# A change to a kernel

A Trainium2 kernel in Tile for eight cores. Each change is traced through the code before it is run; then its result is given, and at the end why.

## The inputs

From the reference program:

~~~python
kernel_name = 'mk_xattn_ffn_d1_seqx_r4_ec5ece'
~~~

The reference program's inputs, by name, type and shape, before any split over the cores:

~~~text
x: bfloat16 [8, 512, 256]
ctx_1024: bfloat16 [8, 1601, 256]
L0_xattn_Wq: bfloat16 [256, 256]
L0_xattn_bq: bfloat16 [256]
L0_xattn_Wk: bfloat16 [256, 256]
L0_xattn_bk: bfloat16 [256]
L0_xattn_Wv: bfloat16 [256, 256]
L0_xattn_bv: bfloat16 [256]
L0_xattn_Wo: bfloat16 [256, 256]
L0_xattn_bo: bfloat16 [256]
L0_ffn_w_gate: bfloat16 [704, 256]
L0_ffn_w_up: bfloat16 [704, 256]
L0_ffn_w_down: bfloat16 [256, 704]
~~~

## The kernel

This version passes the check below. Lines that stand in the diff are not repeated here, as marked.

~~~python
# ... lines 1 to 3 stand in the diff
F32 = mybir.dt.float32
BF = mybir.dt.bfloat16
I32 = mybir.dt.int32
ALU = mybir.AluOpType
ACTF = mybir.ActivationFunctionType
AX = mybir.AxisListType
ALL = ("core_a", "core_b", "hbm")
B, S, D, SK, H, HD, FI = 8, 512, 256, 1601, 16, 16, 704
NT = 13
HORD = (0, 2, 4, 6, 1, 3, 5, 7)
GROUPS = [list(range(8))]
BIG = float(2**22)
SHRINK = 1.0 + 2.0**-20
def input_shard_spec():
    return {
        "x": (ALL, None, None),
        "ctx_1024": (ALL, None, None),
        "L0_ffn_w_gate": (ALL, None),
        "L0_ffn_w_up": (ALL, None),
        "L0_ffn_w_down": (ALL, None),
# ... lines 24 to 171 stand in the diff
        with tc.collective(replica_groups=GROUPS, shared_outs=[wall[:]], sems=1) as cc:
            inc = cc.remote_dma_broadcast_einops(wall[:], wq_s[:], remote_sem=cc.sems[0], repeat="R p f -> S p R f")
            cc.wait_inc(cc.sems[0], inc, acquire=[wall[:]])
        wd = dp.tile([3, 8, 128, 176], BF, name="wd")
# ... lines 176 to 339 stand in the diff
~~~

## The check

Each version is built for the chip and then run in the instruction-level simulator with its race detector on. The run must end, and the outputs must be finite and agree with the reference within bounds. A version can fail by a data race, a semaphore race, a deadlock, NaN or inf, wrong values, a read of memory that it has not written, or a refusal by the build. The simulator fills memory that was never written with NaN and refuses most reads of bytes that still belong to an earlier tile. Tile gives a tile its slot at its first write; tiles of one tag take their slots in the order in which the code first writes them, while other ready work may be reordered; a deadlock over slots is found when the kernel is built.

## Change 1, to the kernel above

~~~diff
--- before.py
+++ after.py
@@ -1,3 +1,4 @@
+from contextlib import ExitStack
 import concourse.bass as bass
 from concourse import mybir
 from concourse.masks import make_identity
@@ -24,148 +25,191 @@
     }
 def kernel(tc, ins, outs):
     nc = tc.nc
+    ET = mybir.EngineType
+    with tc.sbuf_pool(name="const", bufs=1) as cp, tc.sbuf_pool(
+        name="work", bufs=3
+    ) as wp, tc.sbuf_pool(name="pt", bufs=5) as ptp, tc.psum_pool(
+        name="psM", bufs=1
+    ) as psM, tc.tile_pool(
+        name="dr", bufs=1, space=bass.MemoryType.DRAM
+    ) as dp:
+        with tc.manual_schedule(engines={ET.PE, ET.Activation, ET.DVE, ET.Pool}):
+            _kernel(tc, nc, ins, outs, cp, wp, ptp, psM, dp)
+def _kernel(tc, nc, ins, outs, cp, wp, ptp, psM, dp):
     x_d, ctx_d, out_d = ins["x"], ins["ctx_1024"], outs[0]
     V, A, G, T = nc.vector, nc.scalar, nc.gpsimd, nc.tensor
-    with tc.sbuf_pool(name="const", bufs=1) as cp, tc.sbuf_pool(
-        name="work", bufs=2
-    ) as wp, tc.sbuf_pool(name="pt", bufs=6) as ptp, tc.psum_pool(
-        name="psS", bufs=2
-    ) as psS, tc.psum_pool(name="psM", bufs=1) as psM, tc.tile_pool(
-        name="dr", bufs=1, space=bass.MemoryType.DRAM
-    ) as dp:
-        xs = cp.tile([128, 4, D], BF, name="xs")
-        nc.sync.dma_start(out=xs[:], in_=x_d[0].rearrange("(t p) d -> p t d", p=128))
-        wnat = {}
-        for i, k in enumerate(("Wq", "Wk", "Wv", "Wo")):
-            w = cp.tile([128, 2, D], BF, name="n" + k)
-            A.dma_start(out=w[:], in_=ins["L0_xattn_" + k][:, :].rearrange("(b p) d -> p b d", p=128))
-            wnat[k] = w
-        cx = cp.tile([128, 12, D], BF, name="cx")
-        cxl = cp.tile([65, D], BF, name="cxl")
-        csrc = ctx_d[0, 0:1536].rearrange("(p t) d -> p t d", t=12)
-        for i in range(3):
-            nc.sync.dma_start(out=cx[:, 4 * i : 4 * i + 4], in_=csrc[:, 4 * i : 4 * i + 4])
-        nc.sync.dma_start(out=cxl[:], in_=ctx_d[0, 1536:1601])
-        bcol = cp.tile([128, 4, 2], BF, name="bcol")
-        for i, k in enumerate(("bq", "bk", "bv")):
-            A.dma_start(out=bcol[:, i], in_=ins["L0_xattn_" + k][:].rearrange("(b p) -> p b", p=128), allow_slow_non_contiguous=True)
-        bo_b = cp.tile([128, D], BF, name="bo_b")
-        A.dma_start(out=bo_b[:], in_=ins["L0_xattn_bo"][:].unsqueeze(0).to_broadcast([128, D]))
-        wsh = cp.tile([128, 3, 11, 16], BF, name="wsh")
-        for i, k in enumerate(("w_gate", "w_up", "w_down")):
-            A.dma_start(
-                out=wsh[:, i],
-                in_=ins["L0_ffn_" + k][:, :].flatten().rearrange("(p n c) -> p n c", p=128, c=16),
+    xs = cp.tile([128, 4, D], BF, name="xs")
+    xsrc = x_d[0].rearrange("(t p) d -> p t d", p=128)
+    wnat = {k: cp.tile([128, 2, D], BF, name="n" + k) for k in ("Wq", "Wk", "Wv", "Wo")}
+    cx = cp.tile([128, 12, D], BF, name="cx")
+    cxl = cp.tile([65, D], BF, name="cxl")
+    csrc = ctx_d[0, 0:1536].rearrange("(p t) d -> p t d", t=12)
+    bcol = cp.tile([128, 4, 2], BF, name="bcol")
+    bo_b = cp.tile([128, D], BF, name="bo_b")
+    wsh = cp.tile([128, 3, 11, 16], BF, name="wsh")
+    def wload(eng, k):
+        eng.dma_start(out=wnat[k][:], in_=ins["L0_xattn_" + k][:, :].rearrange("(b p) d -> p b d", p=128))
+    def bload(i, k):
+        nc.sync.dma_start(
+            out=bcol[:, i], in_=ins["L0_xattn_" + k][:].rearrange("(b p) -> p b", p=128), allow_slow_non_contiguous=True
+        )
+    nc.sync.dma_start(out=xs[:, 0:2], in_=xsrc[:, 0:2])
+    wload(A, "Wq")
+    nc.sync.dma_start(out=cx[:, 0:4], in_=csrc[:, 0:4])
+    wload(A, "Wk")
+    bload(0, "bq")
+    bload(1, "bk")
+    wload(nc.sync, "Wv")
+    nc.sync.dma_start(out=cx[:, 4:8], in_=csrc[:, 4:8])
+    nc.sync.dma_start(out=cx[:, 8:12], in_=csrc[:, 8:12])
+    nc.sync.dma_start(out=cxl[:], in_=ctx_d[0, 1536:1601])
+    nc.sync.dma_start(out=xs[:, 2:4], in_=xsrc[:, 2:4])
+    for i, k in enumerate(("w_gate", "w_up", "w_down")):
+        nc.sync.dma_start(
+            out=wsh[:, i], in_=ins["L0_ffn_" + k][:, :].flatten().rearrange("(p n c) -> p n c", p=128, c=16)
+        )
+    wload(nc.sync, "Wo")
+    bload(2, "bv")
+    nc.sync.dma_start(out=bo_b[:], in_=ins["L0_xattn_bo"][:].unsqueeze(0).to_broadcast([128, D]))
+    warm = cp.tile([128, 1], F32, name="warm")
+    mhalf = cp.tile([128, 4], F32, name="mhalf")
+    G.memset(mhalf[:], -0.5)
+    A.activation(out=warm[:], in_=mhalf[:, 0:1], func=ACTF.Exp)
+    ident = cp.tile([128, 128], BF, name="ident")
+    make_identity(nc, ident[:])
+    pi = cp.tile([128, 1], I32, name="pi")
+    G.iota(pi[:], pattern=[[0, 1]], base=0, channel_multiplier=1)
+    vaug = cp.tile([128, NT, H, HD + 1], BF, name="vaug")
+    G.memset(vaug[:, :, :, HD : HD + 1], 1.0)
+    V.tensor_scalar(out=pi[:], in0=pi[:], scalar1=16, scalar2=4, op0=ALU.bitwise_and, op1=ALU.logical_shift_right)
+    msk = cp.tile([128, 2], F32, name="msk")
+    V.tensor_copy(out=msk[:, 1:2], in_=pi[:])
+    V.tensor_scalar(out=msk[:, 0:1], in0=msk[:, 1:2], scalar1=-1.0, scalar2=1.0, op0=ALU.mult, op1=ALU.add)
+    bcf = cp.tile([128, 2, 2], F32, name="bcf")
+    bqm = cp.tile([128, 2, 2], F32, name="bqm")
+    def rstd(mv, n):
+        ve = wp.tile([128, 2], F32, name="ve", tag="ve")
+        r = wp.tile([128, 2], F32, name="rs", tag="rs")
+        G.tensor_scalar(out=ve[:, :n], in0=mv[:, :n, 1], scalar1=1e-5, scalar2=1.0, op0=ALU.add, op1=ALU.mult)
+        G.tensor_tensor(out=r[:, :n], in0=ve[:, :n], in1=mhalf[:, :n], op=ALU.pow)
+        return r
+    xn = cp.tile([128, 4, D], BF, name="xn")
+    def ln1(t0):
+        st = wp.tile([128, 2, 6], F32, name="st", tag="st")
+        mv = wp.tile([128, 2, 2], F32, name="mv", tag="mv")
+        for t in range(2):
+            V.bn_stats(out=st[:, t], in_=xs[:, t0 + t])
+        for t in range(2):
+            V.bn_aggr(out=mv[:, t], in_=st[:, t])
+        r1 = rstd(mv, 2)
+        yield
+        for t in range(2):
+            V.tensor_scalar(
+                out=xn[:, t0 + t], in0=xs[:, t0 + t], scalar1=mv[:, t, 0:1], scalar2=r1[:, t : t + 1], op0=ALU.subtract, op1=ALU.mult
             )
-        ident = cp.tile([128, 128], BF, name="ident")
-        make_identity(nc, ident[:])
-        pi = cp.tile([128, 1], I32, name="pi")
-        G.iota(pi[:], pattern=[[0, 1]], base=0, channel_multiplier=1)
-        V.tensor_scalar(out=pi[:], in0=pi[:], scalar1=16, scalar2=4, op0=ALU.bitwise_and, op1=ALU.logical_shift_right)
-        msk = cp.tile([128, 2], F32, name="msk")
-        V.tensor_copy(out=msk[:, 1:2], in_=pi[:])
-        V.tensor_scalar(out=msk[:, 0:1], in0=msk[:, 1:2], scalar1=-1.0, scalar2=1.0, op0=ALU.mult, op1=ALU.add)
-        bcf = cp.tile([128, 3, 2], F32, name="bcf")
-        V.tensor_copy(out=bcf[:], in_=bcol[:, 0:3])
-        mhalf = cp.tile([128, 4], F32, name="mhalf")
-        G.memset(mhalf[:], -0.5)
-        vaug = cp.tile([128, NT, H, HD + 1], BF, name="vaug")
-        G.memset(vaug[:], 1.0)
-        def rstd(mv, n):
-            ve = wp.tile([128, 4], F32, name="ve", tag="ve")
-            r = wp.tile([128, 4], F32, name="rs", tag="rs")
-            G.tensor_scalar(out=ve[:, :n], in0=mv[:, :n, 1], scalar1=1e-5, scalar2=1.0, op0=ALU.add, op1=ALU.mult)
-            G.tensor_tensor(out=r[:, :n], in0=ve[:, :n], in1=mhalf[:, :n], op=ALU.pow)
-            return r
-        st = wp.tile([128, 4, 6], F32, name="st", tag="st")
-        mv = wp.tile([128, 4, 2], F32, name="mv", tag="mv")
-        for t in range(4):
-            V.bn_stats(out=st[:, t], in_=xs[:, t])
-            V.bn_aggr(out=mv[:, t], in_=st[:, t])
-        r1 = rstd(mv, 4)
-        xn = cp.tile([128, 4, D], BF, name="xn")
-        for t in range(4):
-            V.tensor_scalar(out=xn[:, t], in0=xs[:, t], scalar1=mv[:, t, 0:1], scalar2=r1[:, t : t + 1], op0=ALU.subtract, op1=ALU.mult)
-        wT = {}
-        def wtrans(k):
-            ps = psS.tile([128, 2, 256], BF, name="wtp", tag="S")
-            w = cp.tile([128, 2, D], BF, name="T" + k)
-            for ki in range(2):
-                for ob in range(2):
-                    T.transpose(out=ps[:, ki, ob * 128 : ob * 128 + 128], in_=wnat[k][:, ob, ki * 128 : ki * 128 + 128], identity=ident[:])
-            V.tensor_copy(out=w[:], in_=ps[:])
-            wT[k] = w
-        wtrans("Wq")
-        xnT = cp.tile([128, 2, S], BF, name="xnT")
-        ps = psS.tile([128, 2, S], BF, name="xtp", tag="S")
-        for ki in range(2):
-            for t in range(4):
-                T.transpose(out=ps[:, ki, t * 128 : t * 128 + 128], in_=xn[:, t, ki * 128 : ki * 128 + 128], identity=ident[:])
-        V.tensor_copy(out=xnT[:], in_=ps[:])
-        qz = cp.tile([128, 2, 2, S], BF, name="qz")
-        ps = psS.tile([128, 2, S], F32, name="qps", tag="S")
-        for b in range(2):
-            for ki in range(2):
-                T.matmul(ps[:, b], lhsT=wT["Wq"][:, ki, b * 128 : b * 128 + 128], rhs=xnT[:, ki], start=ki == 0, stop=ki == 1)
-            for par in range(2):
-                V.tensor_scalar(out=qz[:, b, par], in0=ps[:, b], scalar1=bcf[:, 0, b : b + 1], scalar2=msk[:, par : par + 1], op0=ALU.add, op1=ALU.mult)
-        wtrans("Wk")
-        wtrans("Wv")
-        cT = cp.tile([128, 2, SK], BF, name="cT")
-        kT = cp.tile([128, 2, SK], BF, name="kT")
-        def ctx_chunk(c):
-            n = 512 if c < 3 else 65
-            o = c * 512
-            ps = psS.tile([128, 2, 512], BF, name="ctp", tag="S")
+    def act_copy(out, in_):
+        A.activation(out=out, in_=in_, func=ACTF.Copy)
+    def dve_copy(out, in_):
+        V.tensor_copy(out=out, in_=in_)
+    wT = {k: cp.tile([128, 2, D], BF, name="T" + k) for k in wnat}
+    xnT = cp.tile([128, 2, S], BF, name="xnT")
+    qz = cp.tile([128, 2, 2, S], BF, name="qz")
+    cT = cp.tile([128, 2, SK], BF, name="cT")
+    kT = cp.tile([128, 2, SK], BF, name="kT")
+    def m_tile(shape, dt, name):
+        return psM.tile(shape, dt, name=name, tag="m")
+    def wtrans(k, pt, copy):
+        ps = pt([128, 2, 256], BF, "wtp")
+        for ki in range(2):
+            for ob in range(2):
+                T.transpose(out=ps[:, ki, ob * 128 : ob * 128 + 128], in_=wnat[k][:, ob, ki * 128 : ki * 128 + 128], identity=ident[:])
+        copy(wT[k][:], ps[:])
+    def xtrans(t0, pt, copy):
+        ps = pt([128, 2, 256], BF, "xtp")
+        for ki in range(2):
+            for t in range(2):
+                T.transpose(out=ps[:, ki, t * 128 : t * 128 + 128], in_=xn[:, t0 + t, ki * 128 : ki * 128 + 128], identity=ident[:])
+        copy(xnT[:, :, t0 * 128 : t0 * 128 + 256], ps[:])
+    def qproj(b, q0, pt, split):
+        ps = pt([128, 256], F32, "qps")
+        for ki in range(2):
+            T.matmul(ps[:], lhsT=wT["Wq"][:, ki, b * 128 : b * 128 + 128], rhs=xnT[:, ki, q0 : q0 + 256], start=ki == 0, stop=ki == 1)
+        V.tensor_scalar(out=qz[:, b, 0, q0 : q0 + 256], in0=ps[:], scalar1=bcf[:, 0, b : b + 1], scalar2=msk[:, 0:1], op0=ALU.add, op1=ALU.mult)
+        if split:
+            A.activation(out=qz[:, b, 1, q0 : q0 + 256], in_=ps[:], func=ACTF.Identity, scale=msk[:, 1:2], bias=bqm[:, b, 1:2])
+        else:
+            V.tensor_scalar(out=qz[:, b, 1, q0 : q0 + 256], in0=ps[:], scalar1=bcf[:, 0, b : b + 1], scalar2=msk[:, 1:2], op0=ALU.add, op1=ALU.mult)
+    def ctrans(c, pt, copies):
+        n = 512 if c < 3 else 65
+        o = c * 512
+        ps = pt([128, 2, 512], BF, "ctp")
+        for ki in range(2):
             for j in range(4 if c < 3 else 1):
                 src = cx[:, 4 * c + j] if c < 3 else cxl[:]
                 m = 128 if c < 3 else 65
-                for ki in range(2):
-                    T.transpose(out=ps[:, ki, j * 128 : j * 128 + m], in_=src[:, ki * 128 : ki * 128 + 128], identity=ident[:m, :m])
-            V.tensor_copy(out=cT[:, :, o : o + n], in_=ps[:, :, :n])
-            ps = psS.tile([128, 2, 512], F32, name="kps", tag="S")
-            for b in range(2):
-                for ki in range(2):
-                    T.matmul(ps[:, b, :n], lhsT=wT["Wk"][:, ki, b * 128 : b * 128 + 128], rhs=cT[:, ki, o : o + n], start=ki == 0, stop=ki == 1)
-                V.tensor_scalar(out=kT[:, b, o : o + n], in0=ps[:, b, :n], scalar1=bcf[:, 1, b : b + 1], scalar2=None, op0=ALU.add)
-            for j in range(0, 4 if c < 3 else 1, 2):
-                ps = psS.tile([128, 2, H, HD], F32, name="vps", tag="S")
-                nj = 2 if c < 3 else 1
-                m = 128 if c < 3 else 65
-                for jj in range(nj):
-                    kk = o + (j + jj) * 128
-                    for ki in range(2):
-                        T.matmul(ps[:m, jj], lhsT=cT[:, ki, kk : kk + m], rhs=wT["Wv"][:, ki], start=ki == 0, stop=ki == 1)
-                t0 = 4 * c + j
-                V.tensor_copy(out=vaug[:m, t0 : t0 + nj, :, :HD], in_=ps[:m, :nj])
-        for c in range(4):
-            ctx_chunk(c)
-        wtrans("Wo")
-        ps = psM.tile([128, D], F32, name="crow", tag="m")
-        for ki in range(2):
-            T.matmul(ps[:], lhsT=bcol[:, 2, ki : ki + 1].to_broadcast([128, 128]), rhs=wT["Wo"][:, ki], start=ki == 0, stop=ki == 1)
-        crow = cp.tile([128, D], F32, name="crow_sb")
-        V.tensor_tensor(out=crow[:], in0=ps[:], in1=bo_b[:], op=ALU.add)
-        xr = cp.tile([128, 4, D], F32, name="xr")
-        for t in range(4):
-            G.tensor_tensor(out=xr[:, t], in0=xs[:, t], in1=crow[:], op=ALU.add)
-        def quant(src, dst, nb, floor, tag):
-            P = 128
-            am = wp.tile([P, nb], F32, name="am", tag="am" + tag)
-            sc = wp.tile([P, nb], F32, name="sc", tag="sc" + tag)
-            rs = wp.tile([P, nb], F32, name="rq", tag="rq" + tag)
-            t = wp.tile([P, nb, 16], F32, name="qt", tag="qt" + tag)
-            M = wp.tile([P, nb, 16], F32, name="qM", tag="qM" + tag)
-            V.tensor_reduce(out=am[:], in_=src, axis=AX.X, op=ALU.max, apply_absolute_value=True)
-            V.tensor_scalar(out=sc[:], in0=am[:], scalar1=1.0 / 6.0, scalar2=floor, op0=ALU.mult, op1=ALU.max)
-            V.tensor_scalar(out=rs[:], in0=sc[:], scalar1=SHRINK, scalar2=None, op0=ALU.mult)
-            V.reciprocal(out=rs[:], in_=rs[:])
-            V.tensor_tensor(out=t[:], in0=src, in1=rs[:].unsqueeze(2).to_broadcast([P, nb, 16]), op=ALU.mult)
-            V.tensor_scalar(out=M[:].bitcast(I32), in0=t[:].bitcast(I32), scalar1=0x7FFFFFFF, scalar2=None, op0=ALU.bitwise_and)
-            V.tensor_scalar(out=M[:], in0=M[:], scalar1=1.0, scalar2=BIG, op0=ALU.max, op1=ALU.mult)
-            V.tensor_tensor(out=t[:], in0=t[:], in1=M[:], op=ALU.add)
-            V.tensor_tensor(out=t[:], in0=t[:], in1=M[:], op=ALU.subtract)
-            V.tensor_tensor(out=dst, in0=t[:], in1=sc[:].unsqueeze(2).to_broadcast([P, nb, 16]), op=ALU.mult)
+                T.transpose(out=ps[:, ki, j * 128 : j * 128 + m], in_=src[:, ki * 128 : ki * 128 + 128], identity=ident[:m, :m])
+        if len(copies) == 1:
+            copies[0](cT[:, :, o : o + n], ps[:, :, :n])
+        else:
+            for ki in range(2):
+                copies[ki](cT[:, ki, o : o + n], ps[:, ki, :n])
+    def kproj(c, b, pt, act):
+        n = 512 if c < 3 else 65
+        o = c * 512
+        ps = pt([128, 512], F32, "kps")
+        for ki in range(2):
+            T.matmul(ps[:, :n], lhsT=wT["Wk"][:, ki, b * 128 : b * 128 + 128], rhs=cT[:, ki, o : o + n], start=ki == 0, stop=ki == 1)
+        if act:
+            A.activation(out=kT[:, b, o : o + n], in_=ps[:, :n], func=ACTF.Identity, bias=bcf[:, 1, b : b + 1])
+        else:
+            V.tensor_scalar(out=kT[:, b, o : o + n], in0=ps[:, :n], scalar1=bcf[:, 1, b : b + 1], scalar2=None, op0=ALU.add)
+    def vproj(t0, pt, copy):
+        nj, m = (2, 128) if t0 < 12 else (1, 65)
+        ps = pt([128, 2, H, HD], F32, "vps")
+        for j in range(nj):
+            kk = (t0 + j) * 128
+            for ki in range(2):
+                T.matmul(ps[:m, j], lhsT=cT[:, ki, kk : kk + m], rhs=wT["Wv"][:, ki], start=ki == 0, stop=ki == 1)
+        copy(vaug[:m, t0 : t0 + nj, :, :HD], ps[:m, :nj])
+    with tc.psum_pool(name="psP", bufs=6) as psP:
+        def p_tile(shape, dt, name):
+            return psP.tile(shape, dt, name=name, tag="p")
+        ln = ln1(0)
+        next(ln)
+        wtrans("Wq", p_tile, act_copy)
+        wtrans("Wk", p_tile, act_copy)
+        ctrans(0, p_tile, (act_copy, dve_copy))
+        for _ in ln:
+            pass
+        xtrans(0, p_tile, dve_copy)
+        V.tensor_copy(out=bcf[:], in_=bcol[:, 0:2])
+        V.tensor_tensor(out=bqm[:], in0=bcf[:, 0].unsqueeze(2).to_broadcast([128, 2, 2]), in1=msk[:].unsqueeze(1).to_broadcast([128, 2, 2]), op=ALU.mult)
+        kproj(0, 0, p_tile, True)
+        wtrans("Wv", p_tile, act_copy)
+        qproj(0, 0, p_tile, True)
+    def quant(src, dst, nb, floor, tag, last=False):
+        P = 128
+        am = wp.tile([P, nb], F32, name="am", tag="am" + tag)
+        sc = wp.tile([P, nb], F32, name="sc", tag="sc" + tag)
+        rs = wp.tile([P, nb], F32, name="rq", tag="rq" + tag)
+        t = wp.tile([P, nb, 16], F32, name="qt", tag="qt" + tag)
+        M = wp.tile([P, nb, 16], F32, name="qM", tag="qM" + tag)
+        V.tensor_reduce(out=am[:], in_=src, axis=AX.X, op=ALU.max, apply_absolute_value=True)
+        V.tensor_scalar(out=sc[:], in0=am[:], scalar1=1.0 / 6.0, scalar2=floor, op0=ALU.mult, op1=ALU.max)
+        V.tensor_scalar(out=rs[:], in0=sc[:], scalar1=SHRINK, scalar2=None, op0=ALU.mult)
+        V.reciprocal(out=rs[:], in_=rs[:])
+        V.tensor_tensor(out=t[:], in0=src, in1=rs[:].unsqueeze(2).to_broadcast([P, nb, 16]), op=ALU.mult)
+        V.tensor_scalar(out=M[:].bitcast(I32), in0=t[:].bitcast(I32), scalar1=0x7FFFFFFF, scalar2=None, op0=ALU.bitwise_and)
+        V.tensor_scalar(out=M[:], in0=M[:], scalar1=1.0, scalar2=BIG, op0=ALU.max, op1=ALU.mult)
+        E = V if last else G
+        E.tensor_tensor(out=t[:], in0=t[:], in1=M[:], op=ALU.add)
+        E.tensor_tensor(out=t[:], in0=t[:], in1=M[:], op=ALU.subtract)
+        E.tensor_tensor(out=dst, in0=t[:], in1=sc[:].unsqueeze(2).to_broadcast([P, nb, 16]), op=ALU.mult)
+    gT = cp.tile([128, 2, 2, FI], BF, name="gT")
+    dT = cp.tile([128, 6, D], BF, name="dT")
+    gn = [cp.tile([128, 6, D], BF, name="gn%d" % k) for k in range(2)]
+    dn = cp.tile([128, 2, FI], BF, name="dn")
+    def weights_gather():
         wq_s = cp.tile([128, 528], BF, name="wq_s")
         quant(wsh[:].rearrange("p k n c -> p (k n) c"), wq_s[:].rearrange("p (n c) -> p n c", c=16), 33, 1e-12, "w")
         wall = cp.tile([128, 8, 528], BF, name="wall")
@@ -176,164 +220,272 @@
         for k in range(3):
             nc.sync.dma_start(out=wd[k].rearrange("r p f -> p r f"), in_=wall[:, :, k * 176 : k * 176 + 176])
         wfl = wd[:].rearrange("k r p f -> k (r p f)")
-        gT = cp.tile([128, 2, 2, FI], BF, name="gT")
-        dT = cp.tile([128, 6, D], BF, name="dT")
         for k in range(2):
-            gn = cp.tile([128, 6, D], BF, name="gn%d" % k)
             gsrc = wfl[k].rearrange("(o d) -> o d", d=D)
-            nc.sync.dma_start(out=gn[:, 0:5], in_=gsrc[0:640].rearrange("(t p) d -> p t d", p=128))
-            nc.sync.dma_start(out=gn[0:64, 5], in_=gsrc[640:704])
+            nc.sync.dma_start(out=gn[k][:, 0:5], in_=gsrc[0:640].rearrange("(t p) d -> p t d", p=128))
+            nc.sync.dma_start(out=gn[k][0:64, 5], in_=gsrc[640:704])
+        nc.sync.dma_start(out=dn[:], in_=wfl[2].rearrange("(b p i) -> p b i", b=2, p=128))
+    def gtrans(k, ki):
+        ps = m_tile([128, 768], BF, "gtp")
+        for t in range(6):
+            m = 128 if t < 5 else 64
+            T.transpose(out=ps[:, t * 128 : t * 128 + m], in_=gn[k][:m, t, ki * 128 : ki * 128 + 128], identity=ident[:m, :m])
+        V.tensor_copy(out=gT[:, ki, k], in_=ps[:, :FI])
+    def dtrans(hh):
+        ps = m_tile([128, 3, D], BF, "dtp")
+        for t in range(3):
+            m = 128 if hh * 3 + t < 5 else 64
+            for b in range(2):
+                T.transpose(out=ps[:m, t, b * 128 : b * 128 + 128], in_=dn[:, b, (hh * 3 + t) * 128 : (hh * 3 + t) * 128 + m], identity=ident[:])
+        if hh == 0:
+            V.tensor_copy(out=dT[:, 0:3], in_=ps[:])
+        else:
+            V.tensor_copy(out=dT[:, 3:5], in_=ps[:, 0:2])
+            V.tensor_copy(out=dT[:64, 5], in_=ps[:64, 2])
+    crow = cp.tile([128, D], F32, name="crow_sb")
+    xr = cp.tile([128, 4, D], F32, name="xr")
+    def const_row():
+        ps = m_tile([128, D], F32, "crow")
+        for ki in range(2):
+            T.matmul(ps[:], lhsT=bcol[:, 2, ki : ki + 1].to_broadcast([128, 128]), rhs=wT["Wo"][:, ki], start=ki == 0, stop=ki == 1)
+        V.tensor_tensor(out=crow[:], in0=ps[:], in1=bo_b[:], op=ALU.add)
+        for t in range(4):
+            G.tensor_tensor(out=xr[:, t], in0=xs[:, t], in1=crow[:], op=ALU.add)
+    def rest():
+        mt, dc = m_tile, dve_copy
+        vproj(0, mt, dc)
+        yield
+        vproj(2, mt, dc)
+        yield
+        for c in (1, 2, 3):
+            ctrans(c, mt, (dc,))
+            yield
+            kproj(c, 0, mt, False)
+            yield
+            vproj(4 * c, mt, dc)
+            yield
+            if c < 3:
+                vproj(4 * c + 2, mt, dc)
+                yield
+        qproj(1, 0, mt, False)
+        yield
+        for c in range(4):
+            kproj(c, 1, mt, False)
+            yield
+        weights_gather()
+        yield
+        yield
+        ln = ln1(2)
+        next(ln)
+        yield
+        yield
+        for _ in ln:
+            pass
+        xtrans(2, mt, dc)
+        yield
+        qproj(0, 256, mt, False)
+        yield
+        qproj(1, 256, mt, False)
+        yield
+        wtrans("Wo", mt, dc)
+        yield
+        const_row()
+        yield
+        for k in range(2):
             for ki in range(2):
-                ps = psM.tile([128, 768], BF, name="gtp", tag="m")
-                for t in range(6):
-                    m = 128 if t < 5 else 64
-                    T.transpose(out=ps[:, t * 128 : t * 128 + m], in_=gn[:m, t, ki * 128 : ki * 128 + 128], identity=ident[:m, :m])
-                V.tensor_copy(out=gT[:, ki, k], in_=ps[:, :FI])
-        dn = cp.tile([128, 2, FI], BF, name="dn")
-        nc.sync.dma_start(out=dn[:], in_=wfl[2].rearrange("(b p i) -> p b i", b=2, p=128))
+                gtrans(k, ki)
+                yield
         for hh in range(2):
-            ps = psM.tile([128, 3, D], BF, name="dtp", tag="m")
-            for t in range(3):
-                m = 128 if hh * 3 + t < 5 else 64
-                for b in range(2):
-                    T.transpose(out=ps[:m, t, b * 128 : b * 128 + 128], in_=dn[:, b, (hh * 3 + t) * 128 : (hh * 3 + t) * 128 + m], identity=ident[:])
-            if hh == 0:
-                V.tensor_copy(out=dT[:, 0:3], in_=ps[:])
-            else:
-                V.tensor_copy(out=dT[:, 3:5], in_=ps[:, 0:2])
-                V.tensor_copy(out=dT[:64, 5], in_=ps[:64, 2])
-        def attention(q0, n, O):
-            nq = n // 128
-            per = 512 // n
-            acc = None
-            pending = []
-            def flush():
-                nonlocal acc
-                b, blocks, pt, rows = pending.pop(0)
-                for bi, (h, ts) in enumerate(blocks):
-                    for ti, t in enumerate(ts):
-                        for qt in range(nq):
-                            first = state["first"]
-                            state["first"] = False
-                            T.matmul(
-                                acc[:, qt, h],
-                                lhsT=pt[:rows, bi, ti * n + qt * 128 : ti * n + qt * 128 + 128],
-                                rhs=vaug[:rows, t, b * 8 + h],
-                                start=first,
-                                stop=t == 12,
-                                skip_group_check=True,
-                            )
-            state = {}
-            for b in range(2):
-                groups = []
-                cur = []
-                for hs in (HORD[:4], HORD[4:]):
-                    for t0 in range(0, 12, per):
-                        for h in hs:
-                            cur.append((h, list(range(t0, t0 + per))))
-                            if len(cur) == 3:
-                                groups.append((cur, 128))
-                                cur = []
-                assert not cur
-                tl = [(h, [12]) for h in HORD]
-                groups += [(tl[0:3], 65), (tl[3:6], 65), (tl[6:8], 65)]
-                state["first"] = True
-                acc = psM.tile([128, nq, 8, HD + 1], F32, name="acc", tag="acc")
-                for blocks, rows in groups:
-                    sp = psS.tile([128, 3, 512], F32, name="S", tag="S")
-                    pt = ptp.tile([128, 3, 512], BF, name="P", tag="P")
-                    w = n * len(blocks[0][1])
-                    for bi, (h, ts) in enumerate(blocks):
-                        r = 32 * (h // 2)
-                        for ti, t in enumerate(ts):
-                            T.matmul(
-                                sp[:rows, bi, ti * n : ti * n + n],
-                                lhsT=kT[r : r + 32, b, t * 128 : t * 128 + rows],
-                                rhs=qz[r : r + 32, b, h % 2, q0 : q0 + n],
-                                start=True,
-                                stop=True,
-                                tile_position=(r, 0),
-                            )
-                    nb = len(blocks)
-                    A.activation(out=pt[:rows, :nb, :w], in_=sp[:rows, :nb, :w], func=ACTF.Exp, scale=0.25)
-                    if pending:
-                        flush()
-                    pending.append((b, blocks, pt, rows))
-                flush()
-                rec = wp.tile([128, nq, 8], F32, name="rec", tag="rec")
-                V.reciprocal(out=rec[:], in_=acc[:, :, :, HD])
-                V.tensor_tensor(
-                    out=O[:, :, b * 128 : b * 128 + 128].rearrange("p q (h d) -> p q h d", d=HD),
-                    in0=acc[:, :, :, :HD],
-                    in1=rec[:].unsqueeze(3).to_broadcast([128, nq, 8, HD]),
-                    op=ALU.mult,
-                )
-        def ffn(qt, O, last):
-            def pm(shape, dt, name):
-                if last:
-                    return psS.tile(shape, dt, name=name, tag="S")
-                return psM.tile(shape, dt, name=name, tag="m")
-            def transp(src, nblk, name):
-                ps = pm([128, nblk, 128], BF, name + "p")
-                o = wp.tile([128, nblk, 128], BF, name=name, tag=name)
-                for i in range(nblk):
-                    w = min(128, src.shape[1] - i * 128)
-                    T.transpose(out=ps[:w, i], in_=src[:, i * 128 : i * 128 + w], identity=ident[:])
-                    if w < 128:
-                        V.tensor_copy(out=o[:, :i], in_=ps[:, :i])
-                        V.tensor_copy(out=o[:w, i], in_=ps[:w, i])
-                        return o
-                V.tensor_copy(out=o[:], in_=ps[:])
-                return o
-            oT = transp(O, 2, "oT")
-            ps = pm([128, D], F32, "aps")
-            for ki in range(2):
-                T.matmul(ps[:], lhsT=oT[:, ki], rhs=wT["Wo"][:, ki], start=ki == 0, stop=ki == 1)
-            x2 = wp.tile([128, D], F32, name="x2", tag="x2")
-            V.tensor_tensor(out=x2[:], in0=ps[:], in1=xr[:, qt], op=ALU.add)
-            st = wp.tile([128, 6], F32, name="st2", tag="st2")
-            mv = wp.tile([128, 1, 2], F32, name="mv2", tag="mv2")
-            V.bn_stats(out=st[:], in_=x2[:])
-            V.bn_aggr(out=mv[:, 0], in_=st[:])
-            r = rstd(mv, 1)
-            xm = wp.tile([128, 16, 16], F32, name="xm", tag="xm")
-            V.tensor_scalar(out=xm[:].rearrange("p a b -> p (a b)"), in0=x2[:], scalar1=mv[:, 0, 0:1], scalar2=r[:, 0:1], op0=ALU.subtract, op1=ALU.mult)
-            xq = wp.tile([128, D], BF, name="xq", tag="xq")
-            quant(xm[:], xq[:].rearrange("p (a b) -> p a b", b=16), 16, 1e-12, "x")
-            xT = transp(xq, 2, "xT")
-            hq = wp.tile([128, FI], BF, name="hq", tag="hq")
-            npc = 2 if last else 4
-            cw = FI // npc
-            for c in range(npc):
-                if last:
-                    ps = psS.tile([128, 2, 512], F32, name="gu", tag="S")
-                else:
-                    ps = psM.tile([128, 2, 256], F32, name="gu", tag="m")
+            dtrans(hh)
+            yield
+    def ffn(qt, O, last, psS):
+        def pm(shape, dt, name):
+            if last:
+                return psS.tile(shape, dt, name=name, tag="S")
+            return m_tile(shape, dt, name)
+        def transp(src, nblk, name):
+            ps = pm([128, nblk, 128], BF, name + "p")
+            o = wp.tile([128, nblk, 128], BF, name=name, tag=name)
+            for i in range(nblk):
+                w = min(128, src.shape[1] - i * 128)
+                T.transpose(out=ps[:w, i], in_=src[:, i * 128 : i * 128 + w], identity=ident[:])
+                if w < 128:
+                    V.tensor_copy(out=o[:, :i], in_=ps[:, :i])
+                    V.tensor_copy(out=o[:w, i], in_=ps[:w, i])
+                    return o
+            V.tensor_copy(out=o[:], in_=ps[:])
+            return o
+        oT = transp(O, 2, "oT")
+        yield
+        ps = pm([128, D], F32, "aps")
+        for ki in range(2):
+            T.matmul(ps[:], lhsT=oT[:, ki], rhs=wT["Wo"][:, ki], start=ki == 0, stop=ki == 1)
+        x2 = wp.tile([128, D], F32, name="x2", tag="x2")
+        V.tensor_tensor(out=x2[:], in0=ps[:], in1=xr[:, qt], op=ALU.add)
+        st = wp.tile([128, 6], F32, name="st2", tag="st2")
+        mv = wp.tile([128, 1, 2], F32, name="mv2", tag="mv2")
+        V.bn_stats(out=st[:], in_=x2[:])
+        V.bn_aggr(out=mv[:, 0], in_=st[:])
+        r = rstd(mv, 1)
+        yield
+        xm = wp.tile([128, 16, 16], F32, name="xm", tag="xm")
+        V.tensor_scalar(out=xm[:].rearrange("p a b -> p (a b)"), in0=x2[:], scalar1=mv[:, 0, 0:1], scalar2=r[:, 0:1], op0=ALU.subtract, op1=ALU.mult)
+        xq = wp.tile([128, D], BF, name="xq", tag="xq")
+        quant(xm[:], xq[:].rearrange("p (a b) -> p a b", b=16), 16, 1e-12, "x", last)
+        yield
+        yield
+        xT = transp(xq, 2, "xT")
+        yield
+        hq = wp.tile([128, FI], BF, name="hq", tag="hq")
+        cw = FI // 4
+        for hh in range(2):
+            h2 = wp.tile([128, 22, 16], F32, name="h2", tag="h2")
+            h2f = h2[:].rearrange("p a b -> p (a b)")
+            for j in range(2):
+                c = 2 * hh + j
+                ps = pm([128, 2, 256], F32, "gu")
                 for k in range(2):
                     for ki in range(2):
-                        T.matmul(ps[:, k, :cw], lhsT=xT[:, ki], rhs=gT[:, ki, k, c * cw : c * cw + cw], start=ki == 0 and (last or k == 0), stop=ki == 1, skip_group_check=True)
+                        T.matmul(ps[:, k, :cw], lhsT=xT[:, ki], rhs=gT[:, ki, k, c * cw : c * cw + cw], start=ki == 0 and k == 0, stop=ki == 1, skip_group_check=True)
                 th = wp.tile([128, cw], F32, name="th", tag="th")
-                h2 = wp.tile([128, cw // 16, 16], F32, name="h2", tag="h2")
-                h2f = h2[:].rearrange("p a b -> p (a b)")
                 A.activation(out=th[:], in_=ps[:, 0, :cw], func=ACTF.Tanh, scale=0.5)
                 V.scalar_tensor_tensor(out=th[:], in0=th[:], scalar=1.0, in1=ps[:, 0, :cw], op0=ALU.add, op1=ALU.mult)
-                V.tensor_tensor(out=h2f, in0=th[:], in1=ps[:, 1, :cw], op=ALU.mult)
-                quant(h2[:], hq[:, c * cw : c * cw + cw].rearrange("p (a b) -> p a b", b=16), cw // 16, 2e-12, "h")
-            hT = transp(hq, 6, "hT")
-            ps = pm([128, D], F32, "dps")
-            for t in range(6):
-                m = 128 if t < 5 else 64
-                T.matmul(ps[:], lhsT=hT[:m, t], rhs=dT[:m, t], start=t == 0, stop=t == 5)
-            y = wp.tile([128, D], BF, name="y", tag="y")
-            V.scalar_tensor_tensor(out=y[:], in0=ps[:], scalar=0.5, in1=x2[:], op0=ALU.mult, op1=ALU.add)
-            ev = cp.tile([128, 8, D], BF, name="every%d" % qt)
-            with tc.collective(replica_groups=GROUPS, shared_outs=[ev[:]], sems=1) as cc:
-                inc = cc.remote_dma_broadcast_einops(ev[:], y[:], remote_sem=cc.sems[0], repeat="R p f -> S p R f")
-                cc.wait_inc(cc.sems[0], inc, acquire=[ev[:]])
-            nc.sync.dma_start(out=out_d[:, qt * 128 : qt * 128 + 128, :].rearrange("r p d -> p r d"), in_=ev[:])
-        for q0, n in ((0, 256), (256, 128), (384, 128)):
-            O = wp.tile([128, n // 128, D], BF, name="O", tag="O")
-            attention(q0, n, O)
-            for i in range(n // 128):
-                qt = q0 // 128 + i
-                ffn(qt, O[:, i], qt == 3)
+                V.tensor_tensor(out=h2f[:, j * cw : j * cw + cw], in0=th[:], in1=ps[:, 1, :cw], op=ALU.mult)
+                if j == 1:
+                    quant(h2[:], hq[:, hh * 2 * cw : hh * 2 * cw + 2 * cw].rearrange("p (a b) -> p a b", b=16), 22, 2e-12, "h", last)
+                yield
+        yield
+        hT = transp(hq, 6, "hT")
+        yield
+        ps = pm([128, D], F32, "dps")
+        for t in range(6):
+            m = 128 if t < 5 else 64
+            T.matmul(ps[:], lhsT=hT[:m, t], rhs=dT[:m, t], start=t == 0, stop=t == 5)
+        y = wp.tile([128, D], BF, name="y", tag="y")
+        V.scalar_tensor_tensor(out=y[:], in0=ps[:], scalar=0.5, in1=x2[:], op0=ALU.mult, op1=ALU.add)
+        ev = cp.tile([128, 8, D], BF, name="every%d" % qt)
+        with tc.collective(replica_groups=GROUPS, shared_outs=[ev[:]], sems=1) as cc:
+            inc = cc.remote_dma_broadcast_einops(ev[:], y[:], remote_sem=cc.sems[0], repeat="R p f -> S p R f")
+            cc.wait_inc(cc.sems[0], inc, acquire=[ev[:]])
+        nc.sync.dma_start(out=out_d[:, qt * 128 : qt * 128 + 128, :].rearrange("r p d -> p r d"), in_=ev[:])
+    def make_groups():
+        out = []
+        for ci, (q0, n) in enumerate(((0, 256), (256, 128), (384, 128))):
+            per = 512 // n
+            for b in range(2):
+                banks = []
+                for c in range(3):
+                    for hs in (HORD[:4], HORD[4:]):
+                        for t0 in range(4 * c, 4 * c + 4, per):
+                            for h in hs:
+                                banks.append([(h, t0 + j, j * n) for j in range(per)])
+                gs = [(banks[i : i + 3], 128, 512) for i in range(0, len(banks), 3)]
+                tl = [[(2 * k, 12, 0), (2 * k + 1, 12, n)] for k in range(4)]
+                gs += [(tl[0:2], 65, 2 * n), (tl[2:4], 65, 2 * n)]
+                for i, g in enumerate(gs):
+                    out.append((ci, q0, n, b, i == 0, i == len(gs) - 1) + g)
+        return out
+    es = ExitStack()
+    psS = es.enter_context(tc.psum_pool(name="psS", bufs=2))
+    groups = make_groups()
+    pts = {}
+    Os = {}
+    acc = None
+    def emit_qk(i):
+        ci, q0, n, b, first, last, banks, rows, w = groups[i]
+        sp = psS.tile([128, 3, 512], F32, name="S", tag="S")
+        pt = ptp.tile([128, 3, 512], BF, name="P", tag="P")
+        for bi, bank in enumerate(banks):
+            for h, t, col in bank:
+                r = 32 * (h // 2)
+                T.matmul(
+                    sp[:rows, bi, col : col + n],
+                    lhsT=kT[r : r + 32, b, t * 128 : t * 128 + rows],
+                    rhs=qz[r : r + 32, b, h % 2, q0 : q0 + n],
+                    start=True,
+                    stop=True,
+                    tile_position=(r, 0),
+                    skip_group_check=True,
+                )
+        nb = len(banks)
+        A.activation(out=pt[:rows, :nb, :w], in_=sp[:rows, :nb, :w], func=ACTF.Exp, scale=0.25)
+        pts[i] = pt
+    def emit_av(i):
+        nonlocal acc
+        ci, q0, n, b, first, last, banks, rows, w = groups[i]
+        nq = n // 128
+        pt = pts.pop(i)
+        if first:
+            acc = psM.tile([128, nq, 8, HD + 1], F32, name="acc", tag="acc")
+        st = first
+        for bi, bank in enumerate(banks):
+            for h, t, col in bank:
+                for q in range(nq):
+                    T.matmul(
+                        acc[:, q, h],
+                        lhsT=pt[:rows, bi, col + q * 128 : col + q * 128 + 128],
+                        rhs=vaug[:rows, t, b * 8 + h],
+                        start=st,
+                        stop=t == 12,
+                        skip_group_check=True,
+                    )
+                    st = False
+        if last:
+            if b == 0:
+                Os[ci] = wp.tile([128, nq, D], BF, name="O", tag="O%d" % ci)
+            rec = wp.tile([128, nq, 8], F32, name="rec", tag="rec%d" % nq)
+            V.reciprocal(out=rec[:], in_=acc[:, :, :, HD])
+            V.tensor_tensor(
+                out=Os[ci][:, :, b * 128 : b * 128 + 128].rearrange("p q (h d) -> p q h d", d=HD),
+                in0=acc[:, :, :, :HD],
+                in1=rec[:].unsqueeze(3).to_broadcast([128, nq, 8, HD]),
+                op=ALU.mult,
+            )
+            return b == 1
+        return False
+    side = [rest()]
+    waiting = []
+    turn = 0
+    def run_side():
+        nonlocal turn
+        while side:
+            g = side[turn % len(side)]
+            try:
+                next(g)
+                turn += 1
+                return
+            except StopIteration:
+                side.remove(g)
+    def start_ffn(ci):
+        if ci == 0:
+            side.extend([ffn(0, Os[0][:, 0], False, psS), ffn(1, Os[0][:, 1], False, psS)])
+        elif ci == 1:
+            side.append(ffn(2, Os[1][:, 0], False, psS))
+    emit_qk(0)
+    emit_qk(1)
+    run_side()
+    run_side()
+    queue = [0, 1]
+    for i in range(2, len(groups) + 2):
+        if i < len(groups):
+            emit_qk(i)
+            queue.append(i)
+        k = 1 if len(queue) <= 3 else 2
+        if queue and groups[queue[0]][4] and queue[0] > 0 and len(queue) == 3 and i < len(groups):
+            k = 0
+        done = None
+        for _ in range(k):
+            if queue:
+                j = queue.pop(0)
+                if emit_av(j):
+                    done = groups[j][0]
+        run_side()
+        if done is not None:
+            start_ffn(done)
+    while queue:
+        emit_av(queue.pop(0))
+    while side:
+        run_side()
+    for _ in ffn(3, Os[2][:, 0], True, psS):
+        pass
+    es.close()
~~~

### Trace

1. Hunks in order.
 - Import: `ExitStack`.
 - Head: pools move out, `wp` goes from 2 to 3 bufs, `pt` from 6 to 5, `psM` stays 1. A `manual_schedule` on PE, Activation, DVE and Pool is added. The body becomes `_kernel`.
 - Loads: split and reordered. `bcf` shrinks to [128,2,2], `bqm` is new, and the `vaug` memset covers only column HD.
 - Projections: become helper functions over a PSUM allocator. A prologue uses `psP` (6 bufs, tag "p").
 - `quant`: its last three operations go to Pool unless `last`.
 - `gn`, `dn`, `gT`, `dT`: hoisted. `rest()` and `ffn` become generators.
 - Attention: becomes `make_groups`, `emit_qk`, `emit_av`, with side work between.

2. PSUM space. `psP` tiles are at most [128,2,512] BF = 2048 B or [128,512] F32 = 2048 B, one bank each, so 6 banks. `psM` has "m" (at most 2048 B) and "acc" (2·8·17·4 = 1088 B), 2 banks. `psS` is 2 × 3 banks, opened by `es.enter_context` after the `with` of `psP` ends. The peak is 8 of 8 in both phases.

3. SBUF space. The const pool comes to about 95.7 KB: `every` 16384, `wall` 8448, `vaug` 7072, `cT` and `kT` 12.9 KB, `gn` 6144 and so on. One set of `wp` tags is about 21.6 KB, times 3 is 64.7 KB. `pt` is 3072·5 = 15360. The total is near 176 KB, far below 208 KiB.

4. Do the attention groups read `kT` and `qz` before the side work writes them? For n=256, each chunk c has 2·2·4 = 16 banks, so 48 banks make 16 groups plus 2 tail groups. That is 18 per b, 36 for ci=0; ci=1 and ci=2 have 20 each, 76 in all.
 Steps of `rest`: 1–2 vproj(0), vproj(2); 3–6 chunk 1; 7–10 chunk 2; 11–13 chunk 3; 14 qproj(1,0); 15–18 kproj(c,1); 19 gather; 23 xtrans(2); 24–25 qproj at 256; 26 Wo; 27 const_row; 28–33 gT and dT. Two steps run before the loop, then one per trip, so `emit_qk(i)` comes after step i.
 - Groups 0 and 1 need `kT[:,0,0:512]` and `qz[:,0,:,0:256]`, both from the prologue.
 - Group 5 holds banks 15–17 and enters chunk 1; kproj(1,0) is step 4.
 - Group 10 enters chunk 2; step 8. Group 16 needs tile 12; step 12.
 - Group 18 is b=1; steps 14 and 15. Group 36 needs q0=256; steps 24–25.
 Every read follows its write in the code.

5. The same for `vaug`. av(0) runs at i=2 after vproj(0). av(2) reaches tiles 2 and 3 after step 2. av(5) runs at i=7 and needs tile 4, written in step 5. av(10) at i=12 needs step 9. av(16) at i=18 needs step 13. The narrower memset leaves `:HD` to `vproj`; tile 12 is written on 65 rows and read with `rows` = 65. No byte is read unwritten.

6. With four engines in code order, can slots deadlock? The queue after append is 3, one is popped, 2 remain. At i=20, queue[0]=18 is first, so k=0 and 3 remain; at i=21 the queue has 4 and k=2 leaves 2. At most 4 P tiles are live against `bufs=5`. `sp` of i takes the slot of i−2, whose exp was emitted earlier. A new `acc` is written after the earlier `reciprocal` and multiply. Each "m" tile is filled and evacuated inside one generator step. Every wait therefore points at earlier code.

7. Interleaved FFNs. ffn 0 and 1 start when av(35) finishes at i=37, after `rest` ended; ffn 2 starts after av(55). `x2`, `hq`, `h2`, `xT`, `rs` and `mv2` live across yields, at most three generators at once, and `wp` has 3 slots. ffn 3 starts only after `while side: run_side()`. Their first writes keep one order. `rest` has emitted Wo, `xr`, `gT` and `dT` before step 34.

8. Collisions in PSUM. `ctrans(0, ...)` gives one bank to `act_copy` and `dve_copy`, and `qproj` with `split` lets V and A read one `ps`. The Trainium skill on PSUM says two engines reading one bank and quadrant at once raise PSUM_COLLISION, even read against read. Both readers access one tile, and Tile serializes a same-bank pair of engines within one tensor, also for disjoint columns. No printed line turns that off; `manual_schedule` names an order. The suspicion closes on the dependency tracking.

9. Row tiles in `sp`. The tail puts heads 2k and 2k+1 in one bank; `r = 32 * (h // 2)` is equal for both, so one row tile writes the bank. Columns 0..n and n..2n fit 512 for n=256, and `w` = 2n. Main banks hold one head only.

10. Accumulation bits. `gu` is now one bank for both k: start only at `ki == 0 and k == 0`. k=1 finds its bits clear, overwrites, then adds. This agrees with the skill's PSUM rule of first_mm only on the first matmul there. `vproj` completes j=0 before j=1 clears the bank. `acc` starts once per b and no other tile shares its bank.

11. Values. `bqm[:, b, 1:2]` is bq·msk, so Identity gives msk·ps + msk·bq = msk·(ps+bq), equal to the old formula. `bcf` row 1 is bk, loaded by `bload(1, "bk")`; `bcol[:, 2]` is loaded later and read only in `const_row`. h quant uses 22 blocks over 352 = 2·176 columns, still blocks of 16. Context permutation is the same for K and V.

12. Operand legality. Pool's new `quant` operations touch only SBUF tiles `t`, `M`, `sc`, `xq`, `hq`, `wq_s`. Elementwise add and subtract write fp32 `t` between steps, so rounding at BIG remains. DVE two-input operations have at most one PSUM input. ACT takes [128,1] scale and bias.

13. Collectives. Five remain, each with its own `ev` or `wall`; all cores emit the same order. `y` has three slots; the fourth reuse is a tracked write after read. Lines between the printed parts of the gather are unchanged.

14. Weighing: no fault was found. The riskiest access is the split read of one PSUM bank by ACT and DVE in `ctrans(0, p_tile, (act_copy, dve_copy))`, closed by its being one tile, `ps = pt([128, 2, 512], BF, "ctp")`. The handling of collectives under manual order is the remaining unknown. The forecast is a pass.

Verdict before the run: it passes the check (chance of passing: 80 in 100).

### Result

The version passed the check.

## Why change 1 passed

A near version deadlocked:

~~~text
concourse.bass_interp.DeadlockException: Deadlock detected!
Tile x2_2069 (needed by I-2070, InstTensorTensor from kernel.py::324) is waiting for a slot of tag 'x2' (without tag= or offset=, a tile's tag is its name) of pool 'work' (bufs=2); all of that tag's slots are held by x2_1322, x2_1362.
Tile dps_2106 (needed by I-2107, InstMatmult from kernel.py::363) is waiting for a slot of tag 'm' of pool 'psM' (bufs=1); all of that tag's slots are held by aps_2066.
If the tiles on a line above must be live at the same time, raise bufs= for their tag or give some of them another tag.
[cut]
~~~

From that version to this one:

~~~diff
--- before.py
+++ after.py
@@ -28,5 +28,5 @@
     ET = mybir.EngineType
     with tc.sbuf_pool(name="const", bufs=1) as cp, tc.sbuf_pool(
-        name="work", bufs=2
+        name="work", bufs=3
     ) as wp, tc.sbuf_pool(name="pt", bufs=5) as ptp, tc.psum_pool(
         name="psM", bufs=1
@@ -464,4 +464,6 @@
     emit_qk(0)
     emit_qk(1)
+    run_side()
+    run_side()
     queue = [0, 1]
     for i in range(2, len(groups) + 2):
~~~

The place most easily broken is the overlap of three `ffn` generators on `wp`. `rest` makes 33 yields, then ffn 0 and 1 join after av(35) at i=37. They take the 20 turns i=38 to 57, ten each, and `start_ffn(1)` adds ffn 2 at the end of i=57.

`turn` is then 33+20 = 53, and 53 % 3 = 2, so ffn 2 goes first. Its second step, the `x2` write, comes at turn 56 (i=61). Ffn 0 and 1 have made only 11 yields each, and both still have to read their `x2` in `in1=x2[:]`.

Under `manual_schedule`, DVE keeps the written order. With two slots the third `x2` waits for reads placed after it. Ffn 2's `aps` keeps the only "m" slot meanwhile, so a later `dps` cannot start: exactly the message, where x2_1322 and x2_1362 hold tag 'x2' and aps_2066 holds 'm'. Only `ffn` makes `x2`, and ffn 0 and 1 write theirs before ffn 2, so the two holders are theirs, though the message does not name the generators.

`bufs=3` on "work" gives the third generator its slot. The two added `run_side()` lines do not touch this deadlock: `rest` ends before i=37 with or without them, so `turn` is 33 either way. They put vproj(0) before av(0) and kproj(1,0) before `emit_qk(5)`, which would otherwise read unwritten `vaug` and `kT`. Ffn 3 starts only after `while side: run_side()`. The rule, that a tag's `bufs` must cover the tiles live at once in code order when a fixed engine order puts their reads behind the new tile's write, comes from the message and the code.

On a chip. No chip run of this version is shown, and a pass in the simulator leaves that open.

The trace in hindsight. Step 7 decided it: `x2` lives across yields, "at most three generators at once, and `wp` has 3 slots". It gave no turn count; ffn 2 does write `x2` while two others are live.

Step 5 names the wrong first reader in "av(2) reaches tiles 2 and 3": banks 4 to 7 hold tiles 2 and 3, and group 1 holds banks 3 to 5, so av(1) at i=3 reaches them first. This is harmless, since vproj(2) is emitted before the loop.

Step 14 ranked the split read in `ctrans` as riskiest, yet the near version broke on `wp`. The pass settles its doubt about collectives under manual order for the simulator only. Step 13's unchanged gather lines stand in the kernel listing above, so nothing was left out there; its "fourth reuse" is loose, since the fourth `y` makes the first reuse of a slot.

To carry over. When generators are interleaved under a fixed engine order, count from the turn counter how many are live when each tile held across a yield is first written, and compare that with the `bufs` of its tag.
